# Macaron block with two quantised feed-forwards around a gated recurrence

A Trainium2 kernel in raw Bass, and a series of changes to it. Each change is traced through the code, then its result is given.

The kernel keeps all tokens in `resid` as NT tiles of 512 and passes over them three times: a feed-forward, a gated recurrent mixer and a second feed-forward. Each compute engine runs its own program through `over_tiles`, and counting semaphores such as `var_ready`, `rstd_ready`, `turned`, `fc1_done` and `z_added` order the engines. In a feed-forward tile, eight steps of `fc1` on TensorE feed `first_group` and `silu` on ScalarE, `second_group` on VectorE and `g_low` on GpSimd, while `fc2` and `add_group` follow LAG steps behind. The next tile's normalisation is woven into these steps: VectorE takes statistics, GpSimd computes `rstd`, VectorE writes `xhat`, TensorE transposes it, and ScalarE and GpSimd split the result into `h_hi` and `h_lo`. Activations and weights that float32r does not hold exactly are carried as high and low parts, and a run-time flag adds low parts for large integer weights.

## The inputs

The reference program's inputs, by name, type and shape:

~~~text
L0_attn_x: float32 [8, 1024, 256]
L0_attn_Wa: float32 [256, 64]
L0_attn_ba: float32 [64]
L0_attn_Wb: float32 [256, 64]
L0_attn_bb: float32 [64]
L0_attn_Wc: float32 [256, 64]
L0_attn_bc: float32 [64]
L0_attn_Wd: float32 [256, 256]
L0_attn_bd: float32 [256]
L0_attn_Wy: float32 [64, 256]
L0_attn_by: float32 [256]
L0_ffn_ln_gamma: float32 [256]
L0_ffn_ln_beta: float32 [256]
L0_ffn_fc1_q: int32 [256, 1024]
L0_ffn_fc1_scales: float32 [2, 1024]
L0_ffn_fc1_bias: float32 [1024]
L0_ffn_fc2_q: int32 [1024, 256]
L0_ffn_fc2_scales: float32 [8, 256]
L0_ffn_fc2_bias: float32 [256]
~~~

## The kernel

This version passes the check below.

~~~python
from contextlib import ExitStack
import concourse.bass as bass
from concourse import mybir
ALU = mybir.AluOpType
ACT = mybir.ActivationFunctionType
AX = mybir.AxisListType
F32 = mybir.dt.float32
F32R = mybir.dt.float32r
I32 = mybir.dt.int32
P = 128
TILE = 512
SUB = TILE // P
LAG = 3
WHOLE = 4
WIDE = 4096.0
EPS = 1e-5
ZERO_POINT = 128.0
def macaron_kernel(nc, x, wa, ba, wb, bb, wc, bc, wd, bd, wy, by, gamma, beta,
                   q1, s1, b1, q2, s2, b2, out):
    B, S, D = x.shape
    N = wa.shape[1]
    F = q1.shape[1]
    NT = B * S // TILE
    KC = D // P
    FC = F // P
    PAIRS = (NT - 4) // 2
    SUMS = FC - WHOLE + 1
    assert KC == 2 and 2 * N == P and S == 2 * TILE and FC == 8 and NT % 2 == 0
    assert s1.shape[0] == KC and s2.shape[0] == FC
    x_view = x.rearrange("b s d -> (b s) d").rearrange("(t a p) d -> p t a d", p=P, a=SUB)
    out_view = out.rearrange("b s d -> (b s) d").rearrange("(t a p) d -> p t a d", p=P, a=SUB)
    R_S1, R_B1 = 0, KC * FC
    R_S2 = R_B1 + FC
    R_B2 = R_S2 + FC * KC
    R_GAMMA = R_B2 + KC
    R_BETA = R_GAMMA + KC
    R_AB = R_BETA + KC
    R_C = R_AB + 1
    ROWS = R_C + 1
    with ExitStack() as ctx:
        def sb(name, shape, dt=F32):
            return ctx.enter_context(nc.sbuf_tensor(name, shape, dt))
        def sem(name):
            return ctx.enter_context(nc.semaphore(name))
        resid = sb("resid", [P, NT, SUB, D])
        q1_int = sb("q1_int", [P, KC, F], I32)
        q2_int = sb("q2_int", [P, FC, D], I32)
        q1_sb = sb("q1_sb", [P, KC, F], F32R)
        q1_low = sb("q1_low", [P, KC, F], F32R)
        q2_sb = sb("q2_sb", [P, FC - WHOLE, D], F32R)
        q2_low = sb("q2_low", [P, FC - WHOLE, D], F32R)
        w2_hi = sb("w2_hi", [P, WHOLE, D], F32R)
        w2_lo = sb("w2_lo", [P, WHOLE, D], F32R)
        largest = sb("largest", [P, 4])
        wide_flag = sb("wide_flag", [1, 1], I32)
        wab_sb = sb("wab_sb", [P, KC, 2 * N])
        wc_sb = sb("wc_sb", [P, KC, N])
        wd_sb = sb("wd_sb", [P, KC, D])
        wy_sb = sb("wy_sb", [N + 1, D])
        bias_rows = sb("bias_rows", [N + 1, 2, D])
        rows = sb("rows", [ROWS, P])
        cols = sb("cols", [P, ROWS])
        ident = sb("ident", [P, P])
        minus_half = sb("minus_half", [P, 2 * SUB])
        stats = sb("stats", [P, SUB, 6])
        mean_var = sb("mean_var", [P, SUB, 2])
        var_terms = sb("var_terms", [P, 2 * SUB])
        rstd = sb("rstd", [P, 2 * SUB])
        res_scale = sb("res_scale", [P, SUB])
        res_shift = sb("res_shift", [P, SUB])
        wait_holder = sb("wait_holder", [P, 1])
        xhat = sb("xhat", [P, SUB, D])
        h_full = sb("h_full", [P, KC, TILE])
        h_hi = sb("h_hi", [P, 2, KC, TILE], F32R)
        h_lo = sb("h_lo", [P, 2, KC, TILE], F32R)
        u_sb = sb("u_sb", [P, 2, TILE])
        y_sb = sb("y_sb", [P, 2, TILE])
        g_full = sb("g_full", [P, 2, TILE])
        g_hi = sb("g_hi", [P, 4, TILE], F32R)
        g_lo = sb("g_lo", [P, 4, TILE], F32R)
        z_acc = sb("z_acc", [P, 2, KC, TILE])
        assert WHOLE * D == KC * TILE
        s2_wide = z_acc[:, 0, :, :].rearrange("p k (g d) -> p (k g) d", d=D)
        w2_full = z_acc[:, 1, :, :].rearrange("p k (g d) -> p (k g) d", d=D)
        assert FC * D == 2 * KC * TILE
        xn = q2_int[:, :, :].bitcast(F32).rearrange("p g d -> p (g d)")\
            .rearrange("p (b k n) -> p b k n", b=2, k=KC)
        a_sb = sb("a_sb", [N, 2, TILE])
        b_sb = sb("b_sb", [N, 2, TILE])
        c_sb = sb("c_sb", [N, 2, TILE])
        drive = sb("drive", [N, 2, TILE])
        state = sb("state", [N, 2, TILE])
        cs_sb = sb("cs_sb", [N + 1, 2, TILE])
        ps_fc1 = ctx.enter_context(nc.psum_tensor("ps_fc1", [P, 2, KC, TILE], F32))
        ps_z = ctx.enter_context(nc.psum_tensor("ps_z", [P, KC, TILE], F32))
        ps_tr = ctx.enter_context(nc.psum_tensor("ps_tr", [P, TILE], F32))
        ps_back = ctx.enter_context(nc.psum_tensor("ps_back", [P, TILE], F32))
        ps_ab = ps_z[:, 0, :]
        ps_c = ps_z[0:N, 1, :]
        ps_mix = ps_fc1
        x_loaded = [sem("x_loaded_even"), sem("x_loaded_odd")]
        rows_zero = sem("rows_zero")
        rows_loaded = sem("rows_loaded")
        q1_loaded = sem("q1_loaded")
        q2_loaded = sem("q2_loaded")
        mixer_loaded = sem("mixer_loaded")
        ident_zero = sem("ident_zero")
        consts_ready = sem("consts_ready")
        rows_turned = sem("rows_turned")
        cols_ready = sem("cols_ready")
        q1_ready = sem("q1_ready")
        q2_ready = sem("q2_ready")
        s2_loaded = sem("s2_loaded")
        w2_int_ready = sem("w2_int_ready")
        w2_full_ready = sem("w2_full_ready")
        w2_hi_ready = sem("w2_hi_ready")
        w2_ready = sem("w2_ready")
        largest_found = sem("largest_found")
        largest_turned = sem("largest_turned")
        flag_ready = sem("flag_ready")
        wide_full = sem("wide_full")
        wide_ready = sem("wide_ready")
        mixer_ready = sem("mixer_ready")
        stored = sem("stored")
        stats_done = sem("stats_done")
        aggr_done = sem("aggr_done")
        var_ready = sem("var_ready")
        rstd_ready = sem("rstd_ready")
        res_terms = sem("res_terms")
        xhat_ready = sem("xhat_ready")
        resid_scaled = sem("resid_scaled")
        turned = sem("turned")
        turned_out = sem("turned_out")
        h_ready = sem("h_ready")
        fc1_done = sem("fc1_done")
        u_ready = sem("u_ready")
        y_ready = sem("y_ready")
        g_hi_ready = sem("g_hi_ready")
        g_ready = sem("g_ready")
        fc2_done = sem("fc2_done")
        z_added = sem("z_added")
        back_done = sem("back_done")
        ffn_added = sem("ffn_added")
        ab_done = sem("ab_done")
        c_done = sem("c_done")
        a_ready = sem("a_ready")
        b_ready = sem("b_ready")
        c_ready = sem("c_ready")
        drive_ready = sem("drive_ready")
        state_ready = sem("state_ready")
        cs_ready = sem("cs_ready")
        mix_done = sem("mix_done")
        mix_added = sem("mix_added")
        def col(r):
            return cols[:, r:r + 1]
        def wait(eng, signal, count):
            if type(count) is not int or count > 0:
                eng.wait_ge(signal, count)
        def over_tiles(eng, tile):
            tile(0, 0, False, True)
            tile(1, 1, True, True)
            with eng.Fori(0, PAIRS) as i:
                tile(2 * i + 2, 0, True, True)
                tile(2 * i + 3, 1, True, True)
            tile(NT - 2, 0, True, True)
            tile(NT - 1, 1, True, False)
        block = ctx.enter_context(nc.Block())
        @block.sync
        def _(sp):
            sp.wait_ge(rows_zero, 1)
            small = [(s1.rearrange("k (c p) -> (k c) p", p=P), R_S1, KC * FC),
                     (b1.rearrange("(c p) -> c p", p=P), R_B1, FC),
                     (s2.rearrange("g (n p) -> (g n) p", p=P), R_S2, FC * KC),
                     (b2.rearrange("(n p) -> n p", p=P), R_B2, KC),
                     (gamma.rearrange("(k p) -> k p", p=P), R_GAMMA, KC),
                     (beta.rearrange("(k p) -> k p", p=P), R_BETA, KC)]
            sp.dma_start(resid[:, 0, :, :], x_view[:, 0, :, :]).then_inc(x_loaded[0], 16)
            for src, r, n in small:
                sp.dma_start(rows[r:r + n, :], src).then_inc(rows_loaded, 16)
            for v, r, at in ((ba, R_AB, 0), (bb, R_AB, N), (bc, R_C, 0)):
                sp.dma_start(rows[r:r + 1, at:at + N], v.rearrange("(a n) -> a n", a=1)).then_inc(rows_loaded, 16)
            sp.dma_start(s2_wide, s2[0:WHOLE, :].rearrange("(o g) d -> o g d", o=1).broadcast_to([P, WHOLE, D]))\
              .then_inc(s2_loaded, 16)
            sp.dma_start(resid[:, 1, :, :], x_view[:, 1, :, :]).then_inc(x_loaded[1], 16)
            with sp.Fori(0, NT // 2 - 1) as i:
                for par in range(2):
                    sp.wait_ge(x_loaded[par], 16 * i + 16)
                    sp.dma_start(resid[:, 2 * i + (2 + par), :, :],
                                 x_view[:, 2 * i + (2 + par), :, :]).then_inc(x_loaded[par], 16)
            with sp.Fori(0, NT) as t:
                sp.wait_ge(ffn_added, 2 * t + (2 * NT + 2))
                sp.dma_start(out_view[:, t, :, :], resid[:, t, :, :]).then_inc(stored, 16)
            sp.wait_ge(stored, 16 * NT)
        @block.gpsimd
        def _(pool):
            nc.gpsimd.memset(rows[:, :], 0.0).then_inc(rows_zero, 1)
            nc.gpsimd.memset(ident[:, :], 0.0).then_inc(ident_zero, 1)
            pool.wait_ge(ident_zero, 1)
            nc.gpsimd.affine_select(out=ident[:, :], in_=ident[:, :], compare_op=ALU.not_equal, fill=1.0,
                                    base=0, pattern=[[-1, P]], channel_multiplier=1).then_inc(consts_ready, 1)
            pool.wait_ge(consts_ready, 1)
            nc.gpsimd.memset(cs_sb[N:N + 1, :, :], 1.0).then_inc(consts_ready, 1)
            pool.wait_ge(consts_ready, 2)
            nc.gpsimd.memset(minus_half[:, :], -0.5).then_inc(consts_ready, 1)
            pool.wait_ge(consts_ready, 3)
            def rsqrt(ln, n):
                pool.wait_ge(var_ready, ln + 1)
                nc.gpsimd.tensor_tensor(rstd[:, 0:n], var_terms[:, 0:n], minus_half[:, 0:n],
                                        ALU.pow).then_inc(rstd_ready, 1)
            def h_low(ln, ff, par, c):
                pool.wait_ge(turned_out, 2 * ln + (c + 1))
                wait(pool, fc1_done, FC * ff - FC)
                nc.gpsimd.tensor_tensor(h_lo[:, par, c, :], h_full[:, c, :], h_hi[:, par, c, :].bitcast(F32),
                                        ALU.subtract).then_inc(h_ready, 1)
            def g_low(step, slot):
                pool.wait_ge(g_hi_ready, step + 1)
                wait(pool, fc2_done, 2 * step - 6)
                nc.gpsimd.tensor_tensor(g_lo[:, slot % 4, :], g_full[:, slot % 2, :],
                                        g_hi[:, slot % 4, :].bitcast(F32), ALU.subtract).then_inc(g_ready, 1)
            def feed_forward(ff0, ln0):
                def tile(t, par, before, behind):
                    ff, ln = t + ff0, t + ln0
                    for f in range(FC):
                        if before or f >= 1:
                            g_low(FC * ff + (f - 1), f + 7)
                        if behind:
                            if f == 3:
                                rsqrt(ln + 1, 2 * SUB)
                            if f in (6, 7):
                                h_low(ln + 1, ff + 1, 1 - par, f - 6)
                rsqrt(ln0, 2 * SUB)
                if ff0 == 0:
                    pool.wait_ge(s2_loaded, 16)
                    pool.wait_ge(w2_int_ready, 1)
                    nc.gpsimd.tensor_tensor(w2_full, w2_full, s2_wide, ALU.mult).then_inc(w2_full_ready, 1)
                for c in range(KC):
                    h_low(ln0, ff0, 0, c)
                if ff0 == 0:
                    pool.wait_ge(w2_hi_ready, 1)
                    nc.gpsimd.tensor_tensor(w2_lo[:, :, :], w2_full, w2_hi[:, :, :].bitcast(F32),
                                            ALU.subtract).then_inc(w2_ready, 1)
                over_tiles(pool, tile)
                g_low(FC * (ff0 + NT) - 1, 7)
            feed_forward(0, 0)
            def mixer_tile(t, par, before, behind):
                if behind:
                    rsqrt(t + (NT + 1), SUB)
            rsqrt(NT, SUB)
            over_tiles(pool, mixer_tile)
            feed_forward(NT, 2 * NT)
        @block.scalar
        def _(act):
            act.dma_start(q1_int[:, :, :], q1.rearrange("(k p) f -> p k f", p=P)).then_inc(q1_loaded, 16)
            act.dma_start(q2_int[:, :, :], q2.rearrange("(g p) d -> p g d", p=P)).then_inc(q2_loaded, 16)
            for dst, src in ((wab_sb[:, :, 0:N], wa), (wab_sb[:, :, N:2 * N], wb), (wc_sb[:, :, :], wc),
                             (wd_sb[:, :, :], wd)):
                act.dma_start(dst, src.rearrange("(k p) n -> p k n", p=P)).then_inc(mixer_loaded, 16)
            act.dma_start(wy_sb[0:N, :], wy).then_inc(mixer_loaded, 16)
            for i, v in enumerate((by, bd)):
                act.dma_start(bias_rows[N:N + 1, i, :], v.rearrange("(a n) -> a n", a=1)).then_inc(mixer_loaded, 16)
            act.wait_ge(q1_loaded, 16)
            nc.scalar.activation(q1_sb[:, :, :], q1_int[:, :, :], ACT.Copy, bias=-ZERO_POINT).then_inc(q1_ready, 1)
            act.wait_ge(q2_loaded, 16)
            nc.scalar.activation(q2_sb[:, :, :], q2_int[:, WHOLE:FC, :], ACT.Copy,
                                 bias=-ZERO_POINT).then_inc(q2_ready, 1)
            nc.scalar.activation(w2_full, q2_int[:, 0:WHOLE, :], ACT.Copy,
                                 bias=-ZERO_POINT).then_inc(w2_int_ready, 1)
            act.wait_ge(rows_turned, 1)
            nc.scalar.activation(cols[:, :], ps_back[:, 0:ROWS], ACT.Copy).then_inc(cols_ready, 1)
            act.wait_ge(cols_ready, 1)
            def affine(ln, ff, par, c):
                act.wait_ge(turned, 2 * ln + (c + 1))
                wait(act, h_ready, 2 * ff + (c - 1))
                nc.scalar.activation(h_full[:, c, :], ps_tr[:, :], ACT.Identity, bias=col(R_BETA + c),
                                     scale=col(R_GAMMA + c))
                wait(act, fc1_done, FC * ff - FC)
                nc.scalar.activation(h_hi[:, par, c, :], ps_tr[:, :], ACT.Identity, bias=col(R_BETA + c),
                                     scale=col(R_GAMMA + c)).then_inc(turned_out, 1)
            def first_group(step, f):
                act.wait_ge(fc1_done, step + 1)
                wait(act, y_ready, step - 1)
                nc.scalar.activation(u_sb[:, f % 2, :], ps_fc1[:, f % 2, 0, :], ACT.Identity,
                                     bias=col(R_B1 + f), scale=col(R_S1 + f)).then_inc(u_ready, 1)
            def silu(step, slot):
                act.wait_ge(y_ready, step + 1)
                wait(act, g_ready, step - 1)
                nc.scalar.activation(g_full[:, slot % 2, :], y_sb[:, slot % 2, :], ACT.Silu)
                wait(act, fc2_done, 2 * step - 6)
                nc.scalar.activation(g_hi[:, slot % 4, :], y_sb[:, slot % 2, :],
                                     ACT.Silu).then_inc(g_hi_ready, 1)
            def feed_forward(ff0, ln0):
                def tile(t, par, before, behind):
                    ff, ln = t + ff0, t + ln0
                    for f in range(FC):
                        first_group(FC * ff + f, f)
                        if before or f >= 1:
                            silu(FC * ff + (f - 1), f + 7)
                        if behind and f in (5, 6):
                            affine(ln + 1, ff + 1, 1 - par, f - 5)
                for c in range(KC):
                    affine(ln0, ff0, 0, c)
                over_tiles(act, tile)
                silu(FC * (ff0 + NT) - 1, 7)
            feed_forward(0, 0)
            def turn_out(t, par, c):
                act.wait_ge(turned, 2 * t + (2 * NT + c + 1))
                wait(act, mix_done, 2 * t - 2)
                nc.scalar.activation(xn[:, par, c, :], ps_tr[:, :], ACT.Copy).then_inc(turned_out, 1)
            def mixer_tile(t, par, before, behind):
                act.wait_ge(ab_done, t + 1)
                wait(act, cs_ready, t)
                nc.scalar.activation(a_sb[:, par, :], ps_ab[0:N, :], ACT.Sigmoid,
                                     bias=cols[0:N, R_AB:R_AB + 1]).then_inc(a_ready, 1)
                nc.scalar.activation(b_sb[:, par, :], ps_ab[N:2 * N, :], ACT.Identity,
                                     bias=cols[N:2 * N, R_AB:R_AB + 1]).then_inc(b_ready, 1)
                act.wait_ge(c_done, t + 1)
                nc.scalar.activation(c_sb[:, par, :], ps_c, ACT.Tanh,
                                     bias=cols[0:N, R_C:R_C + 1]).then_inc(c_ready, 1)
                if behind:
                    for c in range(KC):
                        turn_out(t + 1, 1 - par, c)
            for c in range(KC):
                turn_out(0, 0, c)
            over_tiles(act, mixer_tile)
            feed_forward(NT, 2 * NT)
        @block.vector
        def _(dve):
            def variance(ln, t, twice):
                for a in range(SUB):
                    last = nc.vector.bn_stats(stats[:, a, :], resid[:, t, a, :])
                last.then_inc(stats_done, 1)
                dve.wait_ge(stats_done, ln + 1)
                nc.vector.memset(wait_holder[:, :], 0.0)
                for a in range(SUB):
                    last = nc.vector.bn_aggr(mean_var[:, a, :], stats[:, a, :])
                last.then_inc(aggr_done, 1)
                dve.wait_ge(aggr_done, ln + 1)
                last = nc.vector.tensor_scalar(var_terms[:, 0:SUB], mean_var[:, :, 1], EPS, None, ALU.add)
                if twice:
                    last = nc.vector.tensor_scalar(var_terms[:, SUB:2 * SUB], mean_var[:, :, 1], 1.0 + EPS,
                                                   EPS * EPS, ALU.mult, ALU.add)
                last.then_inc(var_ready, 1)
            def normalise(ln, t, twice):
                dve.wait_ge(rstd_ready, ln + 1)
                wait(dve, turned, 2 * ln)
                at = SUB if twice else 0
                for a in range(SUB):
                    last = nc.vector.tensor_scalar(xhat[:, a, :], resid[:, t, a, :], mean_var[:, a, 0:1],
                                                   rstd[:, at + a:at + a + 1], ALU.subtract, ALU.mult)
                last.then_inc(xhat_ready, 1)
            def residual(ln, ff, t):
                nc.vector.tensor_scalar(res_scale[:, :], rstd[:, 0:SUB], 0.5, 1.0, ALU.mult, ALU.add)
                nc.vector.scalar_tensor_tensor(out=res_shift[:, :], in0=mean_var[:, :, 0], scalar=-0.5,
                                               in1=rstd[:, 0:SUB], op0=ALU.mult, op1=ALU.mult).then_inc(res_terms, 1)
                dve.wait_ge(res_terms, ff + 1)
                for a in range(SUB):
                    last = nc.vector.tensor_scalar(resid[:, t, a, :], resid[:, t, a, :], res_scale[:, a:a + 1],
                                                   res_shift[:, a:a + 1], ALU.mult, ALU.add)
                last.then_inc(resid_scaled, 1)
            def second_group(step, f):
                dve.wait_ge(u_ready, step + 1)
                wait(dve, g_hi_ready, step - 1)
                nc.vector.scalar_tensor_tensor(out=y_sb[:, f % 2, :], in0=ps_fc1[:, f % 2, 1, :],
                                               scalar=col(R_S1 + FC + f), in1=u_sb[:, f % 2, :],
                                               op0=ALU.mult, op1=ALU.add).then_inc(y_ready, 1)
            def add_group(step, ff, g, par):
                if g < WHOLE - 1:
                    return
                for n in range(KC):
                    dve.wait_ge(fc2_done, 2 * step + (n + 1))
                    r = R_S2 + KC * g + n
                    if g == WHOLE - 1:
                        wait(dve, back_done, 2 * ff - 2)
                        op = nc.vector.tensor_scalar(z_acc[:, par, n, :], ps_z[:, n, :], col(R_B2 + n), None,
                                                     ALU.add)
                    else:
                        dve.wait_ge(z_added, 2 * SUMS * ff + (2 * (g - WHOLE) + n + 1))
                        op = nc.vector.scalar_tensor_tensor(out=z_acc[:, par, n, :], in0=ps_z[:, n, :],
                                                            scalar=col(r), in1=z_acc[:, par, n, :],
                                                            op0=ALU.mult, op1=ALU.add)
                    op.then_inc(z_added, 1)
            def add_ffn(ff, t, half):
                dve.wait_ge(back_done, 2 * ff + (half + 1))
                dve.wait_ge(resid_scaled, ff + 1)
                part = resid[:, t, 2 * half:2 * half + 2, :]
                nc.vector.scalar_tensor_tensor(out=part, in0=ps_back[:, :].rearrange("p (a d) -> p a d", a=2),
                                               scalar=0.25, in1=part, op0=ALU.mult,
                                               op1=ALU.add).then_inc(ffn_added, 1)
            def feed_forward(ff0, ln0):
                def tile(t, par, before, behind):
                    ff, ln = t + ff0, t + ln0
                    for f in range(FC):
                        second_group(FC * ff + f, f)
                        if before or f >= LAG:
                            g = (f - LAG) % FC
                            if f >= LAG:
                                add_group(FC * ff + (f - LAG), ff, g, par)
                            else:
                                add_group(FC * ff + (f - LAG), ff - 1, g, 1 - par)
                        if behind:
                            if f == 3:
                                if ff0 == 0:
                                    loaded_wait(t, par)
                                variance(ln + 1, t + 1, True)
                            if f == 4:
                                normalise(ln + 1, t + 1, True)
                            if f == 5:
                                residual(ln + 1, ff + 1, t + 1)
                        if before and f in (4, 6):
                            add_ffn(ff - 1, t - 1, (f - 4) // 2)
                def loaded_wait(t, par):
                    dve.wait_ge(x_loaded[1 - par], 8 * t + (16 if par == 0 else 24))
                if ff0 == 0:
                    dve.wait_ge(x_loaded[0], 16)
                variance(ln0, 0, True)
                normalise(ln0, 0, True)
                residual(ln0, ff0, 0)
                if ff0 == 0:
                    prepare_weights()
                over_tiles(dve, tile)
                end = ff0 + NT
                for f in range(LAG):
                    add_group(FC * end + f - LAG, end - 1, FC + f - LAG, 1)
                for half in range(2):
                    add_ffn(end - 1, NT - 1, half)
            def prepare_weights():
                dve.wait_ge(q1_ready, 1)
                nc.vector.tensor_reduce(out=largest[:, 0:1], in_=q1_sb[:, :, :].bitcast(F32), axis=AX.XY,
                                        op=ALU.max, apply_absolute_value=True)
                dve.wait_ge(q2_ready, 1)
                nc.vector.tensor_reduce(out=largest[:, 1:2], in_=q2_sb[:, :, :].bitcast(F32), axis=AX.XY,
                                        op=ALU.max, apply_absolute_value=True).then_inc(largest_found, 1)
                dve.wait_ge(largest_found, 1)
                nc.vector.tensor_reduce(out=largest[:, 2:3], in_=largest[:, 0:2], axis=AX.X,
                                        op=ALU.max).then_inc(largest_found, 1)
                dve.wait_ge(largest_turned, 1)
                nc.vector.tensor_reduce(out=largest[0:1, 3:4], in_=ps_z[0:1, 0, 0:P], axis=AX.X,
                                        op=ALU.max).then_inc(largest_found, 1)
                dve.wait_ge(largest_found, 3)
                nc.vector.tensor_scalar(wide_flag[:, :], largest[0:1, 3:4], WIDE, None,
                                        ALU.is_ge).then_inc(flag_ready, 1)
                dve.wait_ge(w2_full_ready, 1)
                nc.vector.tensor_copy(w2_hi[:, :, :], w2_full).then_inc(w2_hi_ready, 1)
                dve.wait_ge(mixer_loaded, 16 * 7)
                nc.vector.tensor_tensor(wy_sb[N:N + 1, :], bias_rows[N:N + 1, 0, :], bias_rows[N:N + 1, 1, :],
                                        ALU.add).then_inc(mixer_ready, 1)
                dve.wait_ge(cols_ready, 1)
                dve.wait_ge(flag_ready, 1)
                wide = dve.value_load(wide_flag[0:1, 0:1], min_val=0, max_val=1)
                with dve.If(wide > 0):
                    for low, high, whole in ((q1_low[:, :, :], q1_sb[:, :, :], q1_int[:, :, :]),
                                             (q2_low[:, :, :], q2_sb[:, :, :], q2_int[:, WHOLE:FC, :])):
                        nc.vector.tensor_scalar(whole.bitcast(F32), whole, -ZERO_POINT, None,
                                                ALU.add).then_inc(wide_full, 1)
                        dve.wait_ge(wide_full, 1 if low.shape[1] == KC else 2)
                        nc.vector.tensor_tensor(low, whole.bitcast(F32), high.bitcast(F32),
                                                ALU.subtract).then_inc(wide_ready, 1)
            feed_forward(0, 0)
            def scan(t, par):
                dve.wait_ge(b_ready, t + 1)
                nc.vector.scalar_tensor_tensor(out=drive[:, par, :], in0=a_sb[:, par, :], scalar=1.0,
                                               in1=b_sb[:, par, :], op0=ALU.subtract,
                                               op1=ALU.mult).then_inc(drive_ready, 1)
                dve.wait_ge(drive_ready, t + 1)
                nc.vector.tensor_tensor_scan(state[:, par, :], a_sb[:, par, :], drive[:, par, :],
                                             state[:, 0, TILE - 1:TILE] if par else 0.0,
                                             ALU.mult, ALU.subtract).then_inc(state_ready, 1)
                dve.wait_ge(state_ready, t + 1)
                dve.wait_ge(c_ready, t + 1)
                wait(dve, mix_done, 2 * t - 2)
                nc.vector.tensor_tensor(cs_sb[0:N, par, :], c_sb[:, par, :], state[:, par, :],
                                        ALU.mult).then_inc(cs_ready, 1)
            def add_mixer(t, par, half):
                dve.wait_ge(mix_done, 2 * t + (half + 1))
                part = resid[:, t, 2 * half:2 * half + 2, :]
                nc.vector.tensor_tensor(part, ps_mix[:, par, half, :].rearrange("p (a d) -> p a d", a=2), part,
                                        ALU.add).then_inc(mix_added, 1)
            def mixer_tile(t, par, before, behind):
                if behind:
                    variance(t + (NT + 1), t + 1, False)
                    normalise(t + (NT + 1), t + 1, False)
                scan(t, par)
                for half in range(2):
                    add_mixer(t, par, half)
            variance(NT, 0, False)
            normalise(NT, 0, False)
            over_tiles(dve, mixer_tile)
            dve.wait_ge(mix_added, 2 * NT)
            feed_forward(NT, 2 * NT)
        @block.tensor
        def _(pe):
            pe.wait_ge(consts_ready, 3)
            pe.wait_ge(rows_loaded, 16 * 9)
            nc.tensor.transpose(ps_back[:, 0:ROWS], rows[:, :], ident[0:ROWS, 0:ROWS]).then_inc(rows_turned, 1)
            def turn(ln, c):
                pe.wait_ge(xhat_ready, ln + 1)
                wait(pe, turned_out, 2 * ln + c)
                for a in range(SUB):
                    last = nc.tensor.transpose(ps_tr[:, a * P:(a + 1) * P], xhat[:, a, c * P:(c + 1) * P],
                                               ident[:, :])
                last.then_inc(turned, 1)
            def products(out, pairs, start=True, stop=True):
                for i, (w, v) in enumerate(pairs):
                    last = nc.tensor.matmul(out, w, v, start=start and i == 0, stop=stop and i == len(pairs) - 1)
                return last
            def fc1(step, ff, f, par):
                if f == 0:
                    pe.wait_ge(h_ready, 2 * ff + 2)
                wait(pe, y_ready, step - 1)
                for k in range(KC):
                    last = products(ps_fc1[:, f % 2, k, :],
                                    [(w[:, k, f * P:(f + 1) * P], h[:, par, k, :])
                                     for w in q1_parts for h in (h_hi, h_lo)])
                last.then_inc(fc1_done, 1)
            def fc2(step, ff, g):
                pe.wait_ge(g_ready, step + 1)
                for n in range(KC):
                    if g == 0:
                        wait(pe, z_added, 2 * SUMS * ff + (n - 1))
                    if g >= WHOLE:
                        pe.wait_ge(z_added, 2 * SUMS * ff + (2 * (g - WHOLE) + n + 1))
                    if g < WHOLE:
                        weights = [w[:, g, n * P:(n + 1) * P] for w in (w2_hi, w2_lo)]
                    else:
                        weights = [w[:, g - WHOLE, n * P:(n + 1) * P] for w in q2_parts]
                    products(ps_z[:, n, :], [(w, v[:, g % 4, :]) for w in weights for v in (g_hi, g_lo)],
                             start=g == 0 or g >= WHOLE, stop=g >= WHOLE - 1).then_inc(fc2_done, 1)
            def turn_back(ff, par, half):
                pe.wait_ge(z_added, 2 * SUMS * ff + 2 * SUMS)
                wait(pe, ffn_added, 2 * ff + half)
                for a in range(2):
                    at = (2 * half + a) * P
                    for n in range(KC):
                        last = nc.tensor.transpose(ps_back[:, a * D + n * P:a * D + (n + 1) * P],
                                                   z_acc[:, par, n, at:at + P], ident[:, :])
                last.then_inc(back_done, 1)
            def feed_forward(ff0, ln0):
                def tile(t, par, before, behind):
                    ff, ln = t + ff0, t + ln0
                    for f in range(FC):
                        fc1(FC * ff + f, ff, f, par)
                        if before or f >= LAG:
                            fc2(FC * ff + (f - LAG), ff if f >= LAG else ff - 1, (f - LAG) % FC)
                        if behind and f in (5, 6):
                            turn(ln + 1, f - 5)
                        if before and f in (3, 5):
                            turn_back(ff - 1, 1 - par, (f - 3) // 2)
                if ff0:
                    for c in range(KC):
                        turn(ln0, c)
                over_tiles(pe, tile)
                end = ff0 + NT
                for f in range(LAG):
                    fc2(FC * end + f - LAG, end - 1, FC + f - LAG)
                for half in range(2):
                    turn_back(end - 1, 1, half)
            def mixer_tile(t, par, before, behind):
                pe.wait_ge(turned_out, 2 * t + (2 * NT + 2))
                wait(pe, b_ready, t)
                for k in range(KC):
                    last = nc.tensor.matmul(ps_ab, wab_sb[:, k, :], xn[:, par, k, :],
                                            start=k == 0, stop=k == KC - 1)
                last.then_inc(ab_done, 1)
                wait(pe, c_ready, t)
                for k in range(KC):
                    last = nc.tensor.matmul(ps_c, wc_sb[:, k, :], xn[:, par, k, :],
                                            start=k == 0, stop=k == KC - 1)
                last.then_inc(c_done, 1)
                wait(pe, mix_added, 2 * t - 2)
                for a in range(SUB):
                    for k in range(KC):
                        nc.tensor.matmul(ps_mix[:, par, a // 2, (a % 2) * D:(a % 2 + 1) * D],
                                         xn[:, par, k, a * P:(a + 1) * P], wd_sb[:, k, :],
                                         start=a % 2 == 0 and k == 0, stop=False, skip_group_check=True)
                if behind:
                    for c in range(KC):
                        turn(t + (NT + 1), c)
                pe.wait_ge(cs_ready, t + 1)
                for a in range(SUB):
                    mm = nc.tensor.matmul(ps_mix[:, par, a // 2, (a % 2) * D:(a % 2 + 1) * D],
                                          cs_sb[:, par, a * P:(a + 1) * P], wy_sb[:, :],
                                          start=False, stop=a % 2 == 1, skip_group_check=True)
                    if a % 2:
                        mm.then_inc(mix_done, 1)
            def program():
                feed_forward(0, 0)
                pe.wait_ge(mixer_ready, 1)
                for c in range(KC):
                    turn(NT, c)
                pe.wait_ge(ffn_added, 2 * NT)
                over_tiles(pe, mixer_tile)
                pe.wait_ge(mix_added, 2 * NT)
                feed_forward(NT, 2 * NT)
            for c in range(KC):
                turn(0, c)
            pe.wait_ge(largest_found, 2)
            nc.tensor.transpose(ps_z[0:1, 0, 0:P], largest[:, 2:3], ident[:, :]).then_inc(largest_turned, 1)
            pe.wait_ge(cols_ready, 1)
            pe.wait_ge(w2_ready, 1)
            pe.wait_ge(flag_ready, 1)
            wide = pe.value_load(wide_flag[0:1, 0:1], min_val=0, max_val=1)
            with pe.If(wide > 0):
                q1_parts, q2_parts = (q1_sb, q1_low), (q2_sb, q2_low)
                pe.wait_ge(wide_ready, 2)
                program()
            with pe.Else():
                q1_parts, q2_parts = (q1_sb,), (q2_sb,)
                program()
_INS = ['L0_attn_x', 'L0_attn_Wa', 'L0_attn_ba', 'L0_attn_Wb', 'L0_attn_bb', 'L0_attn_Wc', 'L0_attn_bc',
        'L0_attn_Wd', 'L0_attn_bd', 'L0_attn_Wy', 'L0_attn_by', 'L0_ffn_ln_gamma', 'L0_ffn_ln_beta',
        'L0_ffn_fc1_q', 'L0_ffn_fc1_scales', 'L0_ffn_fc1_bias', 'L0_ffn_fc2_q', 'L0_ffn_fc2_scales',
        'L0_ffn_fc2_bias']
def kernel(**inputs):
    import numpy as _np
    import concourse.bacc as _bacc
    from concourse import mybir as _mybir
    from concourse.bass_utils import run_bass_kernel_spmd as _run
    nc = _bacc.Bacc("TRN2", target_bir_lowering=False, num_devices=1)
    arrays, args = {}, []
    for name in _INS:
        a = _np.ascontiguousarray(inputs[name])
        arrays[f"in_{name}"] = a
        args.append(nc.dram_tensor(f"in_{name}", a.shape, _mybir.dt.from_np(a.dtype), kind="ExternalInput").ap())
    shape = inputs['L0_attn_x'].shape
    out = nc.dram_tensor("out_x", shape, _mybir.dt.float32, kind="ExternalOutput").ap()
    macaron_kernel(nc, *args, out)
    r = _run(nc, [arrays], core_ids=[0])
    return r.results[0]["out_x"]
~~~

## The check

Each version is built for the chip and then run in the instruction-level simulator with its race detector on. The run must end, and the outputs must be finite and agree with the reference within bounds. A version can fail by a data race (a PSUM bank conflict among them), a semaphore race, a deadlock, NaN or inf, wrong values, a read of memory that it has not written, or a refusal by the build. The simulator fills memory that was never written with NaN and refuses most reads of bytes that still belong to an earlier tile.

## Change 1, to the kernel above

~~~diff
--- before.py
+++ after.py
@@ -157,13 +157,13 @@
             if type(count) is not int or count > 0:
                 eng.wait_ge(signal, count)
         def over_tiles(eng, tile):
-            tile(0, 0, False, True)
-            tile(1, 1, True, True)
+            tile(0, 0, 0, 2)
+            tile(1, 1, 1, 2)
             with eng.Fori(0, PAIRS) as i:
-                tile(2 * i + 2, 0, True, True)
-                tile(2 * i + 3, 1, True, True)
-            tile(NT - 2, 0, True, True)
-            tile(NT - 1, 1, True, False)
+                tile(2 * i + 2, 0, 2, 2)
+                tile(2 * i + 3, 1, 2, 2)
+            tile(NT - 2, 0, 2, 1)
+            tile(NT - 1, 1, 2, 0)
         block = ctx.enter_context(nc.Block())
         @block.sync
         def _(sp):
@@ -223,11 +223,10 @@
                     for f in range(FC):
                         if before or f >= 1:
                             g_low(FC * ff + (f - 1), f + 7)
-                        if behind:
-                            if f == 3:
-                                rsqrt(ln + 1, 2 * SUB)
-                            if f in (6, 7):
-                                h_low(ln + 1, ff + 1, 1 - par, f - 6)
+                        if behind >= 1 and f in (2, 5):
+                            h_low(ln + 1, ff + 1, 1 - par, f // 5)
+                        if behind >= 2 and f == 4:
+                            rsqrt(ln + 2, 2 * SUB)
                 rsqrt(ln0, 2 * SUB)
                 if ff0 == 0:
                     pool.wait_ge(s2_loaded, 16)
@@ -239,6 +238,7 @@
                     pool.wait_ge(w2_hi_ready, 1)
                     nc.gpsimd.tensor_tensor(w2_lo[:, :, :], w2_full, w2_hi[:, :, :].bitcast(F32),
                                             ALU.subtract).then_inc(w2_ready, 1)
+                rsqrt(ln0 + 1, 2 * SUB)
                 over_tiles(pool, tile)
                 g_low(FC * (ff0 + NT) - 1, 7)
             feed_forward(0, 0)
@@ -295,8 +295,8 @@
                         first_group(FC * ff + f, f)
                         if before or f >= 1:
                             silu(FC * ff + (f - 1), f + 7)
-                        if behind and f in (5, 6):
-                            affine(ln + 1, ff + 1, 1 - par, f - 5)
+                        if behind and f in (1, 4):
+                            affine(ln + 1, ff + 1, 1 - par, f // 4)
                 for c in range(KC):
                     affine(ln0, ff0, 0, c)
                 over_tiles(act, tile)
@@ -397,19 +397,17 @@
                                 add_group(FC * ff + (f - LAG), ff, g, par)
                             else:
                                 add_group(FC * ff + (f - LAG), ff - 1, g, 1 - par)
-                        if behind:
-                            if f == 3:
+                        if behind >= 2:
+                            if f == 4:
                                 if ff0 == 0:
-                                    loaded_wait(t, par)
-                                variance(ln + 1, t + 1, True)
-                            if f == 4:
-                                normalise(ln + 1, t + 1, True)
+                                    dve.wait_ge(x_loaded[par], 8 * t + (32 if par == 0 else 24))
+                                variance(ln + 2, t + 2, True)
                             if f == 5:
-                                residual(ln + 1, ff + 1, t + 1)
-                        if before and f in (4, 6):
-                            add_ffn(ff - 1, t - 1, (f - 4) // 2)
-                def loaded_wait(t, par):
-                    dve.wait_ge(x_loaded[1 - par], 8 * t + (16 if par == 0 else 24))
+                                normalise(ln + 2, t + 2, True)
+                            if f == 6:
+                                residual(ln + 2, ff + 2, t + 2)
+                        if before and f in (5, 7):
+                            add_ffn(ff - 1, t - 1, (f - 5) // 2)
                 if ff0 == 0:
                     dve.wait_ge(x_loaded[0], 16)
                 variance(ln0, 0, True)
@@ -417,6 +415,10 @@
                 residual(ln0, ff0, 0)
                 if ff0 == 0:
                     prepare_weights()
+                    dve.wait_ge(x_loaded[1], 16)
+                variance(ln0 + 1, 1, True)
+                normalise(ln0 + 1, 1, True)
+                residual(ln0 + 1, ff0 + 1, 1)
                 over_tiles(dve, tile)
                 end = ff0 + NT
                 for f in range(LAG):
@@ -541,10 +543,10 @@
                         fc1(FC * ff + f, ff, f, par)
                         if before or f >= LAG:
                             fc2(FC * ff + (f - LAG), ff if f >= LAG else ff - 1, (f - LAG) % FC)
-                        if behind and f in (5, 6):
-                            turn(ln + 1, f - 5)
-                        if before and f in (3, 5):
-                            turn_back(ff - 1, 1 - par, (f - 3) // 2)
+                        if behind and f in (0, 3):
+                            turn(ln + 1, f // 3)
+                        if before and f in (4, 6):
+                            turn_back(ff - 1, 1 - par, (f - 4) // 2)
                 if ff0:
                     for c in range(KC):
                         turn(ln0, c)
~~~

The change runs `variance`, `normalise` and `residual` of both feed-forwards two tiles ahead instead of one, adds a second tile's set before the loop, and moves `rsqrt`, `turn`, `affine`, `h_low`, `turn_back` and `add_ffn` to other steps. Two things are to be checked: whether every `turned` and `rstd_ready` count that `normalise` awaits is reachable, and whether each `x_loaded` count covers tile `t + 2`.

`normalise` waits for `rstd_ready` at its `ln + 1` and for `turned` at `2 * ln`. The prologue's second call needs `ln0 + 2` and `2 * ln0 + 2`. GpSimd's `rsqrt(ln0 + 1, 2 * SUB)` follows the `w2_lo` subtraction, and its `var_ready` comes from `variance(ln0 + 1, 1, True)`, issued after `prepare_weights()`, so the weight handshake is already over. Both `turn(ln0, c)` calls precede TensorE's loop.

In tile `t`, step 5 needs `ln + 3` and `2 * ln + 4`. `rsqrt(ln + 2, 2 * SUB)` at GpSimd's step 4 needs `variance` from VectorE's step 4 and, through `g_low` and `silu`, `y_ready` from its step 3. `turn(ln + 1, f // 3)` at TensorE's step 3 needs `affine` from ScalarE's step 1. All of this precedes VectorE's step 5, and both sides make 2 + (NT - 2) = NT calls.

Loads of tiles 2k and 2k+1 bring their semaphores to 16(k+1). For even `t`, tile `t + 2` needs 8t+32; for odd `t`, 8t+24. The wait states these counts, and tile 1 gets 16 in the prologue.

Verdict: it passes the check.

Result: the version passed the check.

## Change 2, on top of change 1

~~~diff
--- before.py
+++ after.py
@@ -10,7 +10,7 @@
 P = 128
 TILE = 512
 SUB = TILE // P
-LAG = 3
+LAG = 4
 WHOLE = 4
 WIDE = 4096.0
 EPS = 1e-5
@@ -238,7 +238,6 @@
                     pool.wait_ge(w2_hi_ready, 1)
                     nc.gpsimd.tensor_tensor(w2_lo[:, :, :], w2_full, w2_hi[:, :, :].bitcast(F32),
                                             ALU.subtract).then_inc(w2_ready, 1)
-                rsqrt(ln0 + 1, 2 * SUB)
                 over_tiles(pool, tile)
                 g_low(FC * (ff0 + NT) - 1, 7)
             feed_forward(0, 0)
~~~

The change raises `LAG` from 3 to 4, so that `fc2` and `add_group` run one step later, and removes the `rsqrt(ln0 + 1, 2 * SUB)` call before GpSimd's tile loop. Two things are to be checked: whether `g_hi` and `g_lo` slots are free when `silu` and `g_low` write them, and whether every `rstd_ready` count that `normalise` awaits has an `rsqrt` that can supply it.

`g_hi` and `g_lo` have four slots, and step s uses slot s % 4, last used by step s-4. `silu` and `g_low` wait for `fc2_done` at `2 * step - 6`, which is two counts for each of steps 0 to s-4. With `LAG` at 4, TensorE issues `fc2` for s-4 right after `fc1` for s, and that `fc2` needs `g_ready` at s-3 and, for some groups, `z_added` from `add_group` for s-5. The slots are free when written.

GpSimd's calls are now `rsqrt(ln0, 2 * SUB)`, which brings `rstd_ready` to 1, and then `rsqrt(ln + 2, 2 * SUB)` at step 4 of tile 0. VectorE's prologue `normalise(ln0 + 1, 1, True)` waits for 2. GpSimd stands earlier, at `g_low` in step 1, waiting for `g_hi_ready` at 1. ScalarE must pass `first_group` for step 1, which waits for `fc1_done` at 2, before the first `silu`. TensorE, after one `fc1`, stands in `turn(ln + 1, f // 3)` waiting for `xhat_ready` at 2, which that same `normalise` would raise. The circle of four engines is closed.

A second fault stays unreached: `rsqrt(ln + 2, 2 * SUB)` itself waits for `var_ready` at 3.

Verdict: it deadlocks.

Result: the version deadlocked.

~~~text
DeadlockException: Deadlock detected!
simulate(): machine quiescent with 15 timeline(s) still parked — deadlock:
  Core 0: PE waits for DVE, DVE waits for PL, PL waits for ACT, ACT waits for PE.
  The program has branches, so an instruction said to be still to come may never run.
  Core 0: PE is stuck at I-6665 (EventSemaphore, just before kernel.py:500): xhat_ready (Sem130) is 1 and
~~~

## Change 3, on top of change 1

~~~diff
--- before.py
+++ after.py
@@ -225,7 +225,7 @@
                             g_low(FC * ff + (f - 1), f + 7)
                         if behind >= 1 and f in (2, 5):
                             h_low(ln + 1, ff + 1, 1 - par, f // 5)
-                        if behind >= 2 and f == 4:
+                        if behind >= 2 and f == 3:
                             rsqrt(ln + 2, 2 * SUB)
                 rsqrt(ln0, 2 * SUB)
                 if ff0 == 0:
@@ -398,16 +398,16 @@
                             else:
                                 add_group(FC * ff + (f - LAG), ff - 1, g, 1 - par)
                         if behind >= 2:
-                            if f == 4:
+                            if f == 3:
                                 if ff0 == 0:
                                     dve.wait_ge(x_loaded[par], 8 * t + (32 if par == 0 else 24))
                                 variance(ln + 2, t + 2, True)
+                            if f == 4:
+                                normalise(ln + 2, t + 2, True)
                             if f == 5:
-                                normalise(ln + 2, t + 2, True)
-                            if f == 6:
                                 residual(ln + 2, ff + 2, t + 2)
-                        if before and f in (5, 7):
-                            add_ffn(ff - 1, t - 1, (f - 5) // 2)
+                        if before and f in (4, 6):
+                            add_ffn(ff - 1, t - 1, (f - 4) // 2)
                 if ff0 == 0:
                     dve.wait_ge(x_loaded[0], 16)
                 variance(ln0, 0, True)
@@ -545,8 +545,8 @@
                             fc2(FC * ff + (f - LAG), ff if f >= LAG else ff - 1, (f - LAG) % FC)
                         if behind and f in (0, 3):
                             turn(ln + 1, f // 3)
-                        if before and f in (4, 6):
-                            turn_back(ff - 1, 1 - par, (f - 4) // 2)
+                        if before and f in (3, 5):
+                            turn_back(ff - 1, 1 - par, (f - 3) // 2)
                 if ff0:
                     for c in range(KC):
                         turn(ln0, c)
~~~

The change moves `rsqrt`, `variance`, `normalise`, `residual`, `add_ffn` and `turn_back` of the feed-forward tiles one step earlier, and leaves `turn`, `affine` and `h_low` in place. Two things are to be checked: whether `turn_back` at `f == 3` can get the `z_added` count covering all of the previous tile's sums, and whether `normalise` at `f == 4` overwrites `xhat` only after both `turn` calls have read it.

`SUMS` is 5, so a tile raises `z_added` by 10, and `turn_back` for tile `ff - 1` waits for 10 * ff. The last two increments come from `add_group` with g = 7, which VectorE runs at step 2 of tile `ff` because `LAG` is 3. It waits for `fc2` of that group, issued by TensorE at its step 2. Neither needs anything from TensorE's step 3 of that tile or later. The first `add_ffn` at step 4 then finds `back_done` from step 3, and the second `turn_back` at step 5 finds `ffn_added` from VectorE's step 4.

`normalise(ln + 2, t + 2, True)` waits for `turned` at 2 * ln + 4, which includes `turn(ln + 1, f // 3)` at steps 0 and 3. The increment sits on the last of four transposes; the Trainium skill's TensorE page states that matmuls complete in program order, so all reads of `xhat` are over. The step 3 `turn` needs `turned_out` from ScalarE's step 1, and `rsqrt` at GpSimd's step 3 needs `variance` from VectorE's step 3. Neither awaits VectorE's step 4, so the wait is met and `xhat` is safely overwritten.

Verdict: it passes the check.

Result: the version passed the check.

## Change 4, on top of change 3

~~~diff
--- before.py
+++ after.py
@@ -228,6 +228,7 @@
                         if behind >= 2 and f == 3:
                             rsqrt(ln + 2, 2 * SUB)
                 rsqrt(ln0, 2 * SUB)
+                rsqrt(ln0 + 1, 2 * SUB)
                 if ff0 == 0:
                     pool.wait_ge(s2_loaded, 16)
                     pool.wait_ge(w2_int_ready, 1)
~~~

The change inserts a call `rsqrt(ln0 + 1, 2 * SUB)` on GpSimd directly after `rsqrt(ln0, 2 * SUB)` and keeps the later call with the same arguments. Two things are to be checked: whether `var_ready` can reach `ln0 + 2` before GpSimd signals `w2_full_ready`, and whether `rstd_ready` rises exactly once for each normalisation.

In the first feed-forward `ln0` is 0, so the inserted call waits for `var_ready` at 2. VectorE's `variance(ln0, 0, True)` raises it to 1. The second increment comes from `variance(ln0 + 1, 1, True)`, which stands after `prepare_weights()`. Inside `prepare_weights`, `dve.wait_ge(w2_full_ready, 1)` precedes the copy into `w2_hi`.

`w2_full_ready` is raised by GpSimd's multiplication of `w2_full` by `s2_wide`. On GpSimd that multiplication comes after the inserted `rsqrt`. GpSimd therefore waits at `var_ready` 1 for an increment behind VectorE's wait, and VectorE waits at `w2_full_ready` 0 for an instruction behind GpSimd's wait. Two engines hold each other, and neither count can move.

For `rstd_ready`, `normalise` runs once for `ln0 + 1`, but the two calls with that argument would add two counts, so `rstd_ready` would stand at 3 after two normalisations. The wait at 3 for normalisation 2 would then be met by a repeat of normalisation 1. This second fault needs both calls to finish, and the deadlock stops GpSimd at the first of them.

Verdict: it deadlocks.

Result: the version deadlocked.

~~~text
DeadlockException: Deadlock detected!
simulate(): machine quiescent with 13 timeline(s) still parked — deadlock:
  Core 0: PL waits for DVE, DVE waits for PL.
  The program has branches, so an instruction said to be still to come may never run.
  Core 0: PL is stuck at I-146 (TensorTensor, kernel.py:208): var_ready (Sem127) is 1 and must be >= 2. DVE I-2196 (TensorScalarPtr, kernel.py:341) would add 1, but comes 22 instructions after I-2159, where DVE is stuck; 16 more instructions would add to it.
  Core 0: DVE is stuck at I-2159 (TensorCopy, kernel.py:446): w2_full_ready (Sem115) is 0 and must be >= 1. PL I-149 (TensorTensor, kernel.py:235) would add 1, but comes 2 instructions after 
~~~

## Change 5, on top of change 3

~~~diff
--- before.py
+++ after.py
@@ -223,10 +223,11 @@
                     for f in range(FC):
                         if before or f >= 1:
                             g_low(FC * ff + (f - 1), f + 7)
-                        if behind >= 1 and f in (2, 5):
-                            h_low(ln + 1, ff + 1, 1 - par, f // 5)
-                        if behind >= 2 and f == 3:
-                            rsqrt(ln + 2, 2 * SUB)
+                        if behind:
+                            if f == 3:
+                                rsqrt(ln + 1, 2 * SUB)
+                            if f in (6, 7):
+                                h_low(ln + 1, ff + 1, 1 - par, f - 6)
                 rsqrt(ln0, 2 * SUB)
                 if ff0 == 0:
                     pool.wait_ge(s2_loaded, 16)
~~~

The change makes GpSimd's feed-forward tile call `rsqrt` for `ln + 1` instead of `ln + 2`, in every tile with `behind` nonzero, and moves its `h_low` calls to steps 6 and 7. Two things are to be checked: whether `h_low` at the later steps still reads `h_full` before `affine` overwrites it, and whether `rstd_ready` at `ln + 3` means `rstd` holds the values of normalisation `ln + 2`.

ScalarE's `affine` writes `h_full[:, c, :]` for `ff + 1` at steps 1 and 4, and next for `ff + 2` one tile later. That later write waits for `h_ready` at 2 * (ff + 2) + c - 1, exactly the count that `h_low` for `ff + 1` and this c brings. Moving `h_low` to steps 6 and 7 delays the write, but the read stays ahead of it.

GpSimd's prologue calls `rsqrt` for normalisations 0 and 1, and `rstd_ready` reaches 2. In tile 0 the changed call is again for normalisation 1: it waits for `var_ready` at 2, already met, and reads `var_terms`. At its own step 3, VectorE issues `variance(ln + 2, t + 2, True)`, which writes `var_terms[:, 0:SUB]`. Its last wait on GpSimd's use of `var_terms` was `rstd_ready` at 2 in the prologue; `second_group` at step 3 waits only for ScalarE counts, whose GpSimd causes lie in that prologue too. The write and the repeated read are unordered: a data race.

The count is wrong as well: 3 can arrive from normalisation 1's values. That fault would act at `normalise`, after the racing write.

Verdict: it fails with a data race.

Result: the version failed with a data race.

~~~text
RaceCondition: Single-core race (core 0)
WRITE(var_terms) without proper synchronization with prior op READ(var_terms) which is Pool instruction #20, but this WRITE is only synchronized with Pool instructions through #16.
Prior Instruction I-163 :  PL TensorTensor wait:S[var_ready]>=2 out=[dt.float32@rstd_set:[[8, 128], [1, 8]]] in=[dt.float32@var_terms_set:[[8, 128], [1, 8]], dt.float32@minus_half_set:[[8, 128], [1, 8]]] op=AluOpType.pow  update:S[rstd_ready]++1
Current Instruction I-2228 : DVE TensorScalarPtr wait:S[aggr_done]>=3 out=[dt.float32@var_terms_set:[[8, 128], [1, 4]]] in=[dt.float32@mean_var_set+1:[[8, 128], [2, 4]], 0.00001] op0=AluOpType.add reverse0=False op1=AluOpType.bypass reverse1=False apply_transpose=False is_tensor_scalar_addr=False is_scalar_tensor_tensor=False is_tensor_tensor_scan=False negate_second_output=False 
~~~
